# Edge-key equality masks in the `counts` phase moved from ScalarE to GpSimd, with the semaphores and scratch buffers reworked to match

A Trainium2 kernel in raw Bass, reviewed for correctness before it was run.

## The reference

~~~python
import numpy as np
import jax
import jax.numpy as jnp
def _softmax(x, axis=-1):
    return jax.nn.softmax(x, axis=axis)
def _gelu(x):
    return jax.nn.gelu(x, approximate=True)
def _silu(x):
    return jax.nn.silu(x)
def _sigmoid(x):
    return jax.nn.sigmoid(x)
def _layernorm(x, axis=-1, eps=1e-05):
    m = jnp.mean(x, axis=axis, keepdims=True)
    v = jnp.var(x, axis=axis, keepdims=True)
    return (x - m) / jnp.sqrt(v + eps)
def _scatter_add(tgt, idx, src, axis=0):
    return tgt.at[idx].add(src)
def _segment_sum(src, seg, n):
    return jax.ops.segment_sum(src, seg, n)
kernel_name = 'mk_gnn_preln_d4_gnn_r32_ed919b'
def setup_inputs(seed: int=0):
    np.random.seed(seed)
    _w = jnp.asarray
    def _rec_inputs():
        import jax
        import jax.numpy as jnp
        _gk = jax.random.key(seed)
        x = -0.0003713 + 1 * jax.random.normal(jax.random.fold_in(_gk, 1), (3125, 128), jnp.float32)
        src = jax.random.randint(jax.random.fold_in(_gk, 2), (50000,), 0, 3125, jnp.int32)
        dst = jax.random.randint(jax.random.fold_in(_gk, 3), (50000,), 0, 3125, jnp.int32)
        _o = jnp.argsort(dst, stable=True)
        src = src[_o]
        dst = dst[_o]
        edge_weight = jax.random.uniform(jax.random.fold_in(_gk, 13), (50000,), jnp.float32, 0.0, 0.999998)
        return (x, src, dst, edge_weight)
    x, src, dst, edge_weight = _rec_inputs()
    def _L0_gnn_setup():
        import jax, jax.numpy as jnp
        import numpy as np
        N = 3125
        E = 50000
        D_IN = 128
        D_OUT = 128
        ALPHA = 0.2
        EPS = 1e-08
        key = jax.random.key(seed)
        kx, kr, kc, kW, ka = jax.random.split(key, 5)
        x = jax.random.normal(kx, (N, D_IN), dtype=jnp.float32)
        row = jax.random.randint(kr, (E,), 0, N)
        col = jax.random.randint(kc, (E,), 0, N)
        stdv_w = 1.0 / np.sqrt(D_OUT)
        W = jax.random.uniform(kW, (D_IN, D_OUT), jnp.float32, -stdv_w, stdv_w)
        stdv_a = 1.0 / np.sqrt(2 * D_OUT)
        a = jax.random.uniform(ka, (2 * D_OUT, 1), jnp.float32, -stdv_a, stdv_a)
        return {'x': x, 'row': row, 'col': col, 'W': W, 'a': a}
    _L0_gnn_all = _L0_gnn_setup()
    _L0_gnn_in = {k: v for k, v in _L0_gnn_all.items() if k in ('W', 'a')}
    del _L0_gnn_all
    def _L1_gnn_setup():
        import jax, jax.numpy as jnp
        import numpy as np
        N_NODES, N_EDGES, D, N_LAYERS = (50000, 25000, 128, 3)
        LN_EPS = 1e-05
        def _layer_norm(h):
            mu = jnp.mean(h, axis=-1, keepdims=True)
            var = jnp.var(h, axis=-1, keepdims=True)
            return (h - mu) * jax.lax.rsqrt(var + LN_EPS)
        key = jax.random.key(seed)
        k0, k1, k2 = jax.random.split(key, 3)
        x = jax.random.normal(k0, (N_NODES, D), dtype=jnp.float32)
        edge_index = jax.random.randint(k1, (2, N_EDGES), 0, N_NODES, dtype=jnp.int64)
        W = jax.random.normal(k2, (N_LAYERS, D, D), dtype=jnp.float32) * (1.0 / np.sqrt(D))
        b = jnp.zeros((N_LAYERS, D), dtype=jnp.float32)
        return {'x': x, 'edge_index': edge_index, 'W': W, 'b': b}
    _L1_gnn_all = _L1_gnn_setup()
    _L1_gnn_in = {k: v for k, v in _L1_gnn_all.items() if k in ('W', 'b')}
    del _L1_gnn_all
    def _L2_gnn_setup():
        import jax, jax.numpy as jnp
        import numpy as np
        N = 3125
        E = 50000
        ANN = 128
        HID = 128
        S = ANN + HID
        L = 5
        MLP_H = 256
        OUT = 128
        def _forward(x, edge_index, W, w_ih, w_hh, b_ih, b_hh, l0_w, l0_b, l1_w, l1_b):
            n = x.shape[0]
            s = W.shape[-1]
            src, dst = (edge_index[0], edge_index[1])
            h = jnp.pad(x, ((0, 0), (0, s - x.shape[-1])))
            def step(h, Wl):
                m = h @ Wl
                agg = jax.ops.segment_sum(m[src], dst, num_segments=n)
                gi = agg @ w_ih.T + b_ih
                gh = h @ w_hh.T + b_hh
                ir, iz, in_ = jnp.split(gi, 3, axis=-1)
                hr, hz, hn = jnp.split(gh, 3, axis=-1)
                r = jax.nn.sigmoid(ir + hr)
                z = jax.nn.sigmoid(iz + hz)
                ng = jnp.tanh(in_ + r * hn)
                h_new = (1.0 - z) * ng + z * h
                return (h_new, None)
            h, _ = jax.lax.scan(step, h, W)
            cat = jnp.concatenate([h, x], axis=-1)
            y = jax.nn.relu(cat @ l0_w.T + l0_b)
            y = jax.nn.relu(y @ l1_w.T + l1_b)
            return y
        key = jax.random.key(seed)
        ks = jax.random.split(key, 12)
        sc = 0.05
        return {'x': jax.random.normal(ks[0], (N, ANN), dtype=jnp.float32), 'edge_index': jax.random.randint(ks[1], (2, E), 0, N, dtype=jnp.int64), 'W': jax.random.normal(ks[2], (L, S, S), dtype=jnp.float32) * sc, 'w_ih': jax.random.normal(ks[3], (3 * S, S), dtype=jnp.float32) * sc, 'w_hh': jax.random.normal(ks[4], (3 * S, S), dtype=jnp.float32) * sc, 'b_ih': jax.random.normal(ks[5], (3 * S,), dtype=jnp.float32) * sc, 'b_hh': jax.random.normal(ks[6], (3 * S,), dtype=jnp.float32) * sc, 'l0_w': jax.random.normal(ks[7], (MLP_H, S + ANN), dtype=jnp.float32) * sc, 'l0_b': jax.random.normal(ks[8], (MLP_H,), dtype=jnp.float32) * sc, 'l1_w': jax.random.normal(ks[9], (OUT, MLP_H), dtype=jnp.float32) * sc, 'l1_b': jax.random.normal(ks[10], (OUT,), dtype=jnp.float32) * sc}
    _L2_gnn_all = _L2_gnn_setup()
    _L2_gnn_in = {k: v for k, v in _L2_gnn_all.items() if k in ('W', 'w_ih', 'w_hh', 'b_ih', 'b_hh', 'l0_w', 'l0_b', 'l1_w', 'l1_b')}
    del _L2_gnn_all
    def _L3_gnn_setup():
        import jax, jax.numpy as jnp
        import numpy as np
        N = 3125
        D = 128
        E = 18750
        key = jax.random.key(seed)
        k = jax.random.split(key, 7)
        x = jax.random.normal(k[0], (N, D), dtype=jnp.float32)
        edge_index = jax.random.randint(k[1], (2, E), 0, N, dtype=jnp.int32)
        edge_weight = jax.random.uniform(k[2], (E,), dtype=jnp.float32)
        s = 1.0 / np.sqrt(D)
        W1 = jax.random.uniform(k[3], (D, D), minval=-s, maxval=s, dtype=jnp.float32)
        b1 = jax.random.uniform(k[4], (D,), minval=-s, maxval=s, dtype=jnp.float32)
        W2 = jax.random.uniform(k[5], (D, D), minval=-s, maxval=s, dtype=jnp.float32)
        b2 = jax.random.uniform(k[6], (D,), minval=-s, maxval=s, dtype=jnp.float32)
        return {'x': x, 'edge_index': edge_index, 'edge_weight': edge_weight, 'W1': W1, 'b1': b1, 'W2': W2, 'b2': b2}
    _L3_gnn_all = _L3_gnn_setup()
    _L3_gnn_in = {k: v for k, v in _L3_gnn_all.items() if k in ('W1', 'b1', 'W2', 'b2')}
    del _L3_gnn_all
    return {'x': x, 'src': src, 'dst': dst, 'edge_weight': edge_weight, 'L0_gnn_W': _L0_gnn_in['W'], 'L0_gnn_a': _L0_gnn_in['a'], 'L1_gnn_W': _L1_gnn_in['W'], 'L1_gnn_b': _L1_gnn_in['b'], 'L2_gnn_W': _L2_gnn_in['W'], 'L2_gnn_w_ih': _L2_gnn_in['w_ih'], 'L2_gnn_w_hh': _L2_gnn_in['w_hh'], 'L2_gnn_b_ih': _L2_gnn_in['b_ih'], 'L2_gnn_b_hh': _L2_gnn_in['b_hh'], 'L2_gnn_l0_w': _L2_gnn_in['l0_w'], 'L2_gnn_l0_b': _L2_gnn_in['l0_b'], 'L2_gnn_l1_w': _L2_gnn_in['l1_w'], 'L2_gnn_l1_b': _L2_gnn_in['l1_b'], 'L3_gnn_W1': _L3_gnn_in['W1'], 'L3_gnn_b1': _L3_gnn_in['b1'], 'L3_gnn_W2': _L3_gnn_in['W2'], 'L3_gnn_b2': _L3_gnn_in['b2']}
def reference(x, src, dst, edge_weight, L0_gnn_W, L0_gnn_a, L1_gnn_W, L1_gnn_b, L2_gnn_W, L2_gnn_w_ih, L2_gnn_w_hh, L2_gnn_b_ih, L2_gnn_b_hh, L2_gnn_l0_w, L2_gnn_l0_b, L2_gnn_l1_w, L2_gnn_l1_b, L3_gnn_W1, L3_gnn_b1, L3_gnn_W2, L3_gnn_b2):
    import jax
    import jax.numpy as jnp
    def _L0_gnn_ref(x, row, col, W, a):
        import jax, jax.numpy as jnp
        import numpy as np
        N = 3125
        E = 50000
        D_IN = 128
        D_OUT = 128
        ALPHA = 0.2
        EPS = 1e-08
        h = x @ W
        n = x.shape[0]
        s_src = h @ a[:D_OUT, 0]
        s_dst = h @ a[D_OUT:, 0]
        e = s_src[row] + s_dst[col]
        e = jnp.where(e > 0, e, ALPHA * e)
        row_max = jax.ops.segment_max(e, row, num_segments=n)
        e_exp = jnp.exp(e - row_max[row])
        row_sum = jax.ops.segment_sum(e_exp, row, num_segments=n)
        row_sum = jnp.maximum(row_sum, EPS)
        att = e_exp / row_sum[row]
        h_prime = jax.ops.segment_sum(att[:, None] * h[col], row, num_segments=n)
        return jax.nn.elu(h_prime)
    def _L1_gnn_ref(x, edge_index, W, b):
        import jax, jax.numpy as jnp
        import numpy as np
        N_NODES, N_EDGES, D, N_LAYERS = (50000, 25000, 128, 3)
        LN_EPS = 1e-05
        def _layer_norm(h):
            mu = jnp.mean(h, axis=-1, keepdims=True)
            var = jnp.var(h, axis=-1, keepdims=True)
            return (h - mu) * jax.lax.rsqrt(var + LN_EPS)
        N = x.shape[0]
        loop = jnp.arange(N, dtype=edge_index.dtype)
        src = jnp.concatenate([edge_index[0], loop])
        dst = jnp.concatenate([edge_index[1], loop])
        deg = jax.ops.segment_sum(jnp.ones_like(src, dtype=x.dtype), dst, num_segments=N)
        dinv = jnp.where(deg > 0, jax.lax.rsqrt(jnp.maximum(deg, 1.0)), 0.0)
        norm = dinv[src] * dinv[dst]
        for l in range(N_LAYERS):
            x_raw = x
            h = x @ W[l]
            msg = h[src] * norm[:, None]
            agg = jax.ops.segment_sum(msg, dst, num_segments=N) + b[l]
            h = jax.nn.relu(agg)
            h = _layer_norm(h)
            x = h + x_raw
        return x
    def _L2_gnn_ref(x, edge_index, W, w_ih, w_hh, b_ih, b_hh, l0_w, l0_b, l1_w, l1_b):
        import jax, jax.numpy as jnp
        import numpy as np
        N = 3125
        E = 50000
        ANN = 128
        HID = 128
        S = ANN + HID
        L = 5
        MLP_H = 256
        OUT = 128
        def _forward(x, edge_index, W, w_ih, w_hh, b_ih, b_hh, l0_w, l0_b, l1_w, l1_b):
            n = x.shape[0]
            s = W.shape[-1]
            src, dst = (edge_index[0], edge_index[1])
            h = jnp.pad(x, ((0, 0), (0, s - x.shape[-1])))
            def step(h, Wl):
                m = h @ Wl
                agg = jax.ops.segment_sum(m[src], dst, num_segments=n)
                gi = agg @ w_ih.T + b_ih
                gh = h @ w_hh.T + b_hh
                ir, iz, in_ = jnp.split(gi, 3, axis=-1)
                hr, hz, hn = jnp.split(gh, 3, axis=-1)
                r = jax.nn.sigmoid(ir + hr)
                z = jax.nn.sigmoid(iz + hz)
                ng = jnp.tanh(in_ + r * hn)
                h_new = (1.0 - z) * ng + z * h
                return (h_new, None)
            h, _ = jax.lax.scan(step, h, W)
            cat = jnp.concatenate([h, x], axis=-1)
            y = jax.nn.relu(cat @ l0_w.T + l0_b)
            y = jax.nn.relu(y @ l1_w.T + l1_b)
            return y
        return _forward(x, edge_index, W, w_ih, w_hh, b_ih, b_hh, l0_w, l0_b, l1_w, l1_b)
    def _L3_gnn_ref(x, edge_index, edge_weight, W1, b1, W2, b2):
        import jax, jax.numpy as jnp
        import numpy as np
        N = 3125
        D = 128
        E = 18750
        row, col = (edge_index[0], edge_index[1])
        msgs = edge_weight[:, None] * x[row]
        agg = jax.ops.segment_sum(msgs, col, num_segments=x.shape[0])
        h = (agg + x) @ W1.T + b1 + agg * x @ W2.T + b2
        out = jax.nn.leaky_relu(h, negative_slope=0.2)
        return out
    edge_index = jnp.stack([src, dst])
    h = jnp.maximum(_layernorm(x, axis=-1), 0.0)
    x = x + _L0_gnn_ref(h, src, dst, L0_gnn_W, L0_gnn_a)
    h = jnp.maximum(_layernorm(x, axis=-1), 0.0)
    x = x + _L1_gnn_ref(h, edge_index, L1_gnn_W, L1_gnn_b)
    h = jnp.maximum(_layernorm(x, axis=-1), 0.0)
    x = x + _L2_gnn_ref(h, edge_index, L2_gnn_W, L2_gnn_w_ih, L2_gnn_w_hh, L2_gnn_b_ih, L2_gnn_b_hh, L2_gnn_l0_w, L2_gnn_l0_b, L2_gnn_l1_w, L2_gnn_l1_b)
    h = jnp.maximum(_layernorm(x, axis=-1), 0.0)
    x = x + _L3_gnn_ref(h, edge_index, edge_weight, L3_gnn_W1, L3_gnn_b1, L3_gnn_W2, L3_gnn_b2)
    return x
_drawn_inputs = setup_inputs
def setup_inputs(seed=0):
    import zlib
    import numpy as np
    out = dict(_drawn_inputs(seed))
    spreads = {'L1_gnn_b': (0.0, 0.1)}
    factors = {'L0_gnn_a': 4.663,
     'L2_gnn_b_ih': 2.756,
     'L2_gnn_b_hh': 3.807,
     'L2_gnn_l0_b': 8.0,
     'L2_gnn_l1_b': 3.418,
     'L3_gnn_b1': 7.652,
     'L3_gnn_b2': 7.212}
    for name, (base, spread) in spreads.items():
        noise = np.random.default_rng([zlib.crc32(name.encode()), seed]).standard_normal(out[name].shape)
        drawn = base * np.exp(spread * noise) if base else spread * noise
        out[name] = jnp.asarray(drawn.astype(out[name].dtype))
    for name, factor in factors.items():
        out[name] = (out[name] * factor).astype(out[name].dtype)
    return out
~~~

## The kernel before

This version passed the check below.

Parts that the change does not touch are left out, as marked.

~~~python
import concourse.bass as bass
from concourse import mybir
from concourse.alu_op_type import AluOpType as ALU
from contextlib import ExitStack
N, D, E = 3125, 128, 50000
P = 125
T = N // P
CH = 500
NQ = CH // P
NC = N // CH
SC = NC + 1
LANE = 128
ET = -(-E // LANE)
EG = 4
WIN = 512 // T
NW = -(-N // WIN)
WC = WIN * T
SB = -(-NW * 4 // LANE)
ROUND = 1.5 * 2.0 ** 23
S2 = 256
GL, CL = 5, 3
GATES = 3 * S2
UP = 256.0
EPS = 1e-5
ALPHA = 0.2
BIG = 60000.0
SPAN = 4
STEP = 4
PAD_SRC, PAD_DST = N + 1, -2
BATCH = 5
NBATCH = 2 * -(-ET // (2 * BATCH))
MERGE = (NW - 1) // STEP
assert (NW - 1) % STEP == 0 and NBATCH == 2 * MERGE + 2 and NBATCH * BATCH <= EG * LANE
ZF = MERGE
ZN = 490
ZW = 4 * ZN
TABLE = ZF * LANE * ZW
DUMP = N * N + 8192
FAR = 1000.0
RAISE = 100000.0
# ... lines 41 to 43 left out
ACT = mybir.ActivationFunctionType
X = mybir.AxisListType.X
def gnn_kernel(nc, x, src, dst, ew, aW, aA, cW, cB, gW, wih, whh, bih, bhh, l0w, l0b, l1w, l1b,
               w1, b1, w2, b2, out):
    ctx = ExitStack()
    def dram(name, shape, dt=f32):
        return nc.dram_tensor(name, shape, dt).ap()
    WT = dram("WT", (TABLE, 1))
# ... lines 52 to 54 left out
    VD = dram("VD", (GL, LANE, 2 * GATES))
# ... lines 56 to 68 left out
    with ctx:
        def sem(name):
            return ctx.enter_context(nc.semaphore(name))
        banks = ctx.enter_context(nc.psum_tensor("banks", [128, 8, 512], f32))
        PS = [banks[:, i, :] for i in range(8)]
        big = ctx.enter_context(nc.sbuf_tensor("big", [128, T * N // 2 + 1], f32))
        A = big[:].bitcast(f16)[0:P, 0:T * N].rearrange("p (t n) -> p t n", n=N)
        with ExitStack() as c:
            def sb(name, shape, dt=f32):
                return c.enter_context(nc.sbuf_tensor(name, shape, dt))
# ... lines 79 to 117 left out
def prepare(nc, sem, PS, big, edges, x, src, dst, ew, aW, aA, gW, wih, whh, l0w, l1w, w1, w2,
            keyD, csD, VD, whhD, l0D, l1D, w12D, xhD):
    with ExitStack() as c:
# ... lines 121 to 166 left out
        V = sb("V", [128, 2, 2 * GATES])
# ... lines 168 to 173 left out
        ABC, EDGES, CS, CAND, ROWS, LESS, VAR, PAIR = range(1, 9)
# ... lines 175 to 186 left out
        HALF = 2 * GATES // 4
        with nc.Block() as block:
            @block.gpsimd
            def _(pool):
                nc.gpsimd.memset(ei[:, 0], PAD_SRC).then_inc(padded, 1)
                nc.gpsimd.memset(ei[:, 1], PAD_DST).then_inc(padded, 1)
# ... lines 193 to 205 left out
                nc.gpsimd.memset(ident[:], 0.0).then_inc(made, 1)
                pool.wait_ge(made, 8)
                nc.gpsimd.affine_select(out=ident[:], in_=ident[:], compare_op=ALU.not_equal, fill=1.0,
                                        base=0, pattern=[[-1, 128]], channel_multiplier=1).then_inc(made, 1)
                pool.wait_ge(dve_did, CAND)
                nc.gpsimd.partition_all_reduce(red[:].rearrange("p a w -> p (a w)"), cand[:].rearrange("p a w -> p (a w)"), 128,
                                               bass.bass_isa.ReduceOp.max).then_inc(red_r, 1)
                pool.wait_ge(dve_did, ROWS)
                pool.wait_ge(cs_out, 16)
                for b in range(SB):
                    nc.gpsimd.indirect_dma_start(out=gath[:, b].rearrange("p a e -> p (a e)"), out_offset=None, in_=csD,
                                                 in_offset=bass.IndirectOffsetOnAxis(ap=tilei[:, b:b + 1], axis=0)).then_inc(gathered, 16)
                pool.wait_ge(gathered, 16 * SB)
            @block.sync
            def _(sp):
# ... lines 221 to 228 left out
                sp.wait_ge(dve_did, EDGES)
                sp.dma_start(keyD.rearrange("(g t) e -> t g e", g=EG), key[:]).then_inc(outs, 16)
                sp.wait_ge(dve_did, CS)
                sp.dma_start(csD.rearrange("(g t) e -> t g e", g=EG), cs[:].rearrange("t g a e -> t g (a e)")).then_inc(cs_out, 16)
                sp.wait_ge(dve_did, PAIR)
                sp.dma_start(xhD, pair[:]).then_inc(outs, 16)
                sp.wait_ge(w_c, len(jobs))
                for d_, s_ in ((whhD, whhT), (l0D, l0T), (l1D, l1T), (w12D, w12T)):
                    sp.dma_start(d_, s_[:].rearrange("p a b -> p (a b)")).then_inc(outs, 16)
                sp.wait_ge(outs, 16 * 6)
            @block.tensor
            def _(pe):
# ... lines 241 to 289 left out
            def _(act):
# ... lines 291 to 300 left out
                for i, (nat, tr, b, a, m) in enumerate(jobs):
                    act.wait_ge(w_t, i + 1)
                    nc.scalar.copy(tr[:, b, a * 128:(a + m) * 128], PS[i % 6][:, 0:m * 128]).then_inc(w_c, 1)
                act.wait_ge(dve_did, VAR)
                act.wait_ge(made, 1)
                nc.scalar.activation(st[:, 1, :], st[:, 0, :], ACT.Sqrt, bias=eps[0:P, :], scale=1.0 / D).then_inc(root_r, 1)
                for i in range(4 * GL):
                    l, j = i // 4, i % 4
# ... lines 309 to 320 left out
            def _(dve):
                n = [0]
                def done(ins):
                    n[0] += 1
                    ins.then_inc(chain, 1)
                    dve.wait_ge(chain, n[0])
                V_ = nc.vector
                dve.wait_ge(loaded, 16 * 9)
# ... lines 329 to 418 left out
                dve.wait_ge(u_t, 1)
                done(V_.tensor_copy(uT[:].rearrange("p h d -> p (h d)"), PS[0][0:P, 0:256]))
                for h, to in enumerate((scol, tcol)):
                    done(V_.tensor_tensor(xn[:], sq[:], uT[:, h:h + 1, :].to_broadcast([P, T, D]), ALU.mult))
                    done(V_.tensor_reduce(to[:], xn[:], X, ALU.add))
                for b in range(SB):
                    dve.wait_ge(gath_t, b + 1)
                    V_.tensor_copy(wcol[:, :, b * LANE:(b + 1) * LANE],
                                   PS[6 + b % 2][:, 0:256].rearrange("p (a r) -> p a r", a=2)).then_inc(gath_c, 1)
def counts(nc, sem, PS, banks, A, edges, keyD, scatD, WT, colD, rowD):
    with ExitStack() as c:
        def sb(name, shape, dt=f32):
            return c.enter_context(nc.sbuf_tensor(name, shape, dt))
        comb, sib, keyc, wc, wp, rank, wcol, visits, tcol, scol, ident = (
            edges[n] for n in ("comb", "sib", "keyc", "wc", "wp", "rank", "wcol", "visits", "tcol", "scol", "ident"))
        pairs = sb("pairs", [128, WC], f16)
        nodes = sb("nodes", [128, P], f16)
        first = sb("first", [128, NW])
        OHP = SPAN * WC
        wide = sb("wide", [128, OHP + 2 * BATCH * LANE])
        ohp = wide[:, 0:OHP].bitcast(f16).rearrange("p (h s n) -> p h s n", h=2, s=SPAN)
        krow = wide[:, OHP:].rearrange("p (h q e) -> p h q e", h=2, q=BATCH)
        acc = wide[0:P, 0:N]
        ohs = sb("ohs", [128, 2, SPAN, P], f16)
        gap = sb("gap", [128, BATCH, LANE])
        eq = sb("eq", [128, 2, BATCH, LANE], bf16)
        kcol = sb("kcol", [128, 2, BATCH])
        onef = sb("onef", [128, 1])
        oneh = sb("oneh", [P, 1], f16)
        dump = sb("dump", [128, 1])
        identh = sb("identh0", [128, 128], f16)
        far = sb("far", [128, 1])
        nzb = sb("nz", [128, SC, CH], f16)
        nz = nzb[0:P]
        zero = nzb[:].rearrange("p b n -> p (b n)").bitcast(f32)[:, 0:ZN].rearrange("p (o z) -> p o z", o=1)
        col = sb("col", [P, 4, T])
        root = sb("root", [P, 3, T])
        top = sb("top", [P, 3, T])
        srows = sb("srows", [T, 2, P])
        thr = sb("thr", [128, 1])
        scat = wcol[:].rearrange("p a r -> p (a r)").bitcast(i32)[:, 0:NBATCH * 2 * BATCH].rearrange("p (b k q) -> p b k q", k=2, q=BATCH)
        names = ("set", "oh_made", "win_r", "win_out", "x_made", "x_prod", "x_added", "k0", "k1", "gap_r", "eq_r",
                 "eq_used", "tp_r", "nz_r", "acc_r", "acc_x", "root_r", "outs", "chain",
                 "kcol_r", "zeros", "tick", "dve_did", "pe_did")
        (set_, oh_made, win_r, win_out, x_made, x_prod, x_added, k0, k1, gap_r, eq_r,
         eq_used, tp_r, nz_r, acc_r, acc_x, root_r,
         outs, chain, kcol_r, zeros, tick, dve_did, pe_did) = (sem("w_" + n) for n in names)
        k_in = (k0, k1)
        SCAT, TOPS, DEGREES, COLS, ROWS = 2, 3, 4, 5, 6
        DEG_T, ROWS_T = 1, SC + 2
        W = [CH] * NC + [N - NC * CH]
        NSET = 9
        sums = banks[:, 4:8, :].rearrange("p b (t k) -> p (b t) k", k=4)
        assert NBATCH * BATCH <= 512
        LAST = N - (NW - 1) * WIN
        def windows(eng, window, merge=None, ahead=0):
            for b in range(ahead):
                merge(0, b)
            with eng.Fori(0, MERGE) as i:
                for j in range(STEP):
                    window(i * STEP + j, WIN, j)
                    if merge and j % 2:
                        b = j // 2 + ahead
                        merge(i + b // 2, b % 2)
            window(NW - 1, LAST, 0)
            if merge:
                for h in range(ahead, 2):
                    merge(MERGE, h)
        def rest(eng, window):
            end = eng.value_load(visits[0:1, 3, 0:1], min_val=1, max_val=NW - 1)
            with eng.Fori(0, end) as w:
                window(w, WIN)
            window(NW - 1, LAST)
        def span(eng, w):
            at = bass.ds(w, 1)
            return (eng.value_load(visits[0:1, 0, at], min_val=0, max_val=(ET + 3) * NW),
                    eng.value_load(visits[0:1, 1, at], min_val=1, max_val=(ET + 3) * NW))
        with nc.Block() as block:
            @block.gpsimd
            def _(pool):
                g = nc.gpsimd
                g.iota(pairs[:], [[1, WC]], base=0, channel_multiplier=0, allow_small_or_imprecise_dtypes=True).then_inc(set_, 1)
                g.iota(nodes[:], [[1, P]], base=0, channel_multiplier=0, allow_small_or_imprecise_dtypes=True).then_inc(set_, 1)
                g.iota(first[:], [[-WC, NW]], base=0, channel_multiplier=0, allow_small_or_imprecise_dtypes=True).then_inc(set_, 1)
                g.iota(dump[:], [[0, 1]], base=DUMP, channel_multiplier=1, allow_small_or_imprecise_dtypes=True).then_inc(set_, 1)
                g.memset(onef[:], 1.0).then_inc(set_, 1)
                g.memset(oneh[:], 1.0).then_inc(set_, 1)
                g.memset(zero, 0.0).then_inc(set_, 1)
                g.memset(far[:], BIG).then_inc(set_, 1)
                g.memset(identh[:], 0.0).then_inc(set_, 1)
                pool.wait_ge(set_, NSET)
                g.affine_select(out=identh[:], in_=identh[:], compare_op=ALU.not_equal, fill=1.0,
                                base=0, pattern=[[-1, 128]], channel_multiplier=1).then_inc(set_, 1)
                pool.wait_ge(set_, NSET + 1)
            @block.sync
            def _(sp):
                sp.wait_ge(set_, NSET)
                def keys(b, h):
                    sp.wait_ge(gap_r, b + 1)
                    rows = keyD[bass.ds(b * BATCH, BATCH), :].rearrange("(o t) e -> o (t e)", o=1)
                    sp.dma_start(krow[:, h].rearrange("p t e -> p (t e)"), rows.to_broadcast([128, BATCH * LANE])).then_inc(k_in[h], 16)
                with sp.Fori(0, MERGE) as i:
                    for h in range(2):
                        keys(2 * i + h, h)
                    sp.dma_start(WT[bass.ds(i * (LANE * ZW), LANE * ZW), :].rearrange("(p a w) o -> p a (w o)", p=LANE, w=ZN),
                                 zero.to_broadcast([128, ZW // ZN, ZN])).then_inc(zeros, 16)
                for h in range(2):
                    keys(2 * MERGE + h, h)
                sp.wait_ge(dve_did, SCAT)
                sp.dma_start(scatD.rearrange("b p c -> p b c"), scat.rearrange("p b k q -> p b (k q)")).then_inc(outs, 16)
                sp.wait_ge(dve_did, COLS)
                sp.dma_start(colD, col[:].rearrange("p a t -> p (a t)")).then_inc(outs, 16)
                sp.wait_ge(dve_did, ROWS)
                sp.dma_start(rowD.rearrange("h (k p) -> k h p", p=P), srows[:]).then_inc(outs, 16)
                sp.wait_ge(outs, 48)
                sp.wait_ge(zeros, 16 * ZF)
            @block.vector
            def _(dve):
                V_ = nc.vector
                dve.wait_ge(set_, NSET + 1)
                def window(w, n, j):
                    dve.wait_ge(win_r, w + 1)
                    V_.tensor_tensor(ohs[:, j % 2], nodes[:, None, :].to_broadcast([128, SPAN, P]),
                                     wcol[:, 1, bass.ds(w * SPAN, SPAN)][:, :, None].to_broadcast([128, SPAN, P]), ALU.is_equal)
                    for k in range(SPAN):
                        last = V_.tensor_scalar(ohp[:, j % 2, k], pairs[:], wcol[:, 0, bass.ds(w * SPAN + k, 1)], None, ALU.is_equal)
                    last.then_inc(oh_made, 1)
                windows(dve, window)
                dve.wait_ge(win_out, NW + 4)
                dve.wait_ge(win_r, NW + 2)
                def more(w, n):
                    v0, v1 = span(dve, w)
                    off = dve.value_load(visits[0:1, 2, bass.ds(w, 1)], min_val=0, max_val=ET + SPAN + int(RAISE))
                    with dve.Fori(v0, v1) as v:
                        t = nc.s_assert_within(v + off - int(RAISE), 0, EG * LANE - 1, skip_runtime_bounds_check_because=
                                               "the table of visits keeps to the edge tiles")
                        V_.tensor_scalar(ohs[:, 0, 0], nodes[:], sib[:, bass.ds(t, 1)], None, ALU.is_equal)
                        V_.tensor_scalar(ohp[:, 0, 0], pairs[:], first[:, bass.ds(w, 1)], comb[:, bass.ds(t, 1)],
                                         ALU.subtract, ALU.is_equal).then_inc(x_made, 1)
                        dve.wait_ge(x_prod, v + 1)
                        dve.sem_inc(tick, 1)
                        part = A[:, :, bass.ds(w * WIN, n)]
                        V_.tensor_tensor(part, part, PS[0][0:P, 0:n * T].rearrange("p (n a) -> p a n", a=T), ALU.add).then_inc(x_added, 1)
                        dve.wait_ge(x_added, v + 1)
                rest(dve, more)
                n = [0]
                def done(ins):
                    n[0] += 1
                    ins.then_inc(chain, 1)
                    dve.wait_ge(chain, n[0])
                nt = NBATCH * BATCH
                dve.wait_ge(eq_used, NBATCH + 2)
                bq = lambda a: a.rearrange("p (b q) -> p b q", q=BATCH)
                V_.tensor_reduce(scat[:, :, 1, :].bitcast(f32), sums[:, 0:nt, 0:3].rearrange("p (b q) k -> p b q k", q=BATCH),
# ... lines 573 to 575 left out
                done(V_.scalar_tensor_tensor(wc[:, 0:nt], sums[:, 0:nt, 3], thr[:], wc[:, 0:nt], ALU.is_gt, ALU.mult))
                V_.tensor_tensor(scat[:, :, 0, :], bq(wc[:, 0:nt]), bq(keyc[:, 0:nt]), ALU.add).then_inc(dve_did, 1)
                dve.wait_ge(dve_did, SCAT)
                V_.memset(acc, 1e30).then_inc(acc_r, SC)
                with dve.Fori(0, T) as j:
                    for b in range(SC):
                        part = acc[:, b * CH:b * CH + W[b]]
# ... lines 583 to 585 left out
                for b in range(SC):
                    dve.wait_ge(pe_did, 1 + b + 1)
                    k = W[b] // P
                    V_.tensor_reduce(top[:, 0, b * NQ:b * NQ + k], PS[b][0:P, 0:W[b]].rearrange("p (k q) -> p k q", k=k), X, ALU.min).then_inc(acc_x, 1)
                dve.wait_ge(acc_x, SC)
                done(V_.tensor_tensor(top[:, 1, :], scol[:], top[:, 0, :], ALU.subtract))
                done(V_.scalar_tensor_tensor(top[:, 2, :], top[:, 1, :], ALPHA, top[:, 1, :], ALU.mult, ALU.max))
                V_.tensor_tensor(top[:, 0, :], scol[:], top[:, 2, :], ALU.subtract)
                done(V_.scalar_tensor_tensor(top[:, 1, :], scol[:], ALPHA, top[:, 2, :], ALU.mult, ALU.subtract))
                V_.tensor_copy(col[:, 0, :], tcol[:]).then_inc(dve_did, 1)
                V_.tensor_scalar(col[:, 1, :], tcol[:], ALPHA, None, ALU.mult)
                dve.wait_ge(pe_did, DEG_T)
                done(V_.tensor_scalar(root[:, 0, :], PS[7][0:P, 0:T], 1.0, None, ALU.add))
                V_.tensor_copy(root[:, 1, :], root[:, 0, :]).then_inc(dve_did, 1)
                dve.wait_ge(root_r, 1)
                done(V_.reciprocal(root[:, 2, :], root[:, 1, :]))
                newton(V_, done, root[:, 2, :], root[:, 0, :], root[:, 1, :])
                V_.tensor_scalar(col[:, 3, :], root[:, 2, :], UP, None, ALU.mult)
                V_.tensor_copy(col[:, 2, :], root[:, 2, :]).then_inc(dve_did, 1)
                dve.wait_ge(pe_did, ROWS_T)
                V_.tensor_copy(srows[:], PS[0][0:T, 0:256].rearrange("p (h c) -> p h c", h=2)[:, :, 0:P]).then_inc(dve_did, 1)
            @block.scalar
            def _(act):
                act.wait_ge(set_, NSET + 1)
                act.sem_inc(win_out, 4)
                act.sem_inc(nz_r, SC)
                act.sem_inc(gap_r, 2)
                def window(w, n, j):
                    act.wait_ge(win_r, w + 3)
                    nc.scalar.copy(A[:, :, bass.ds(w * WIN, n)], PS[j][0:P, 0:n * T].rearrange("p (n a) -> p a n", a=T)).then_inc(win_out, 1)
                def merge(i, h):
                    b = 2 * i + h
                    nc.scalar.copy(kcol[:, h, :], keyc[:, bass.ds(b * BATCH, BATCH)]).then_inc(kcol_r, 1)
                    act.wait_ge(k_in[h], 16 * i + 16)
                    act.wait_ge(kcol_r, b + 1)
                    act.sem_inc(tick, 1)
                    for q in range(BATCH):
                        last = nc.scalar.activation(gap[:, q], krow[:, h, q], ACT.Square, bias=kcol[:, h, q:q + 1], scale=-1.0)
                    last.then_inc(gap_r, 1)
                    act.wait_ge(gap_r, b + 3)
                    act.wait_ge(eq_used, b + 1)
                    nc.scalar.activation(eq[:, h], gap[:], ACT.Relu, bias=onef[:], scale=-2.0).then_inc(eq_r, 1)
                windows(act, window, merge, ahead=1)
                act.wait_ge(zeros, 16 * ZF)
                with act.Fori(0, T) as j:
                    for b in range(SC):
                        act.wait_ge(tp_r, SC * j + b + 1)
                        act.wait_ge(acc_r, SC * j + b + 1)
                        nc.scalar.activation(nz[:, b, 0:W[b]], PS[b][0:P, 0:W[b]], ACT.Relu, scale=-BIG, bias=far[0:P, :]).then_inc(nz_r, 1)
                act.wait_ge(dve_did, DEGREES)
                nc.scalar.activation(root[:, 1, :], root[:, 1, :], ACT.Sqrt).then_inc(root_r, 1)
            @block.tensor
            def _(pe):
                pe.sem_inc(win_r, 2)
                pe.sem_inc(eq_used, 2)
                pe.wait_ge(set_, NSET + 1)
                def window(w, n, j):
                    pe.wait_ge(win_out, w + 1)
                    pe.wait_ge(oh_made, w + 1)
                    for k in range(SPAN):
                        last = nc.tensor.matmul(PS[j][0:P, 0:WC], ohs[:, j % 2, k], ohp[:, j % 2, k], start=(k == 0), stop=(k == SPAN - 1))
                    last.then_inc(win_r, 1)
                def merge(i, h):
                    b = 2 * i + h
                    pe.wait_ge(eq_r, b + 1)
                    for q in range(BATCH):
                        t = bass.ds(b * BATCH + q, 1)
                        last = nc.tensor.matmul(sums[:, t, :].rearrange("p o k -> p (o k)"), eq[:, h, q], wp[:, t, :].rearrange("p o k -> p (o k)"),
                                                start=True, stop=True)
                    last.then_inc(eq_used, 1)
                windows(pe, window, merge)
                def more(w, n):
                    v0, v1 = span(pe, w)
                    with pe.Fori(v0, v1) as v:
                        pe.wait_ge(x_made, v + 1)
                        nc.tensor.matmul(PS[0][0:P, 0:WC], ohs[:, 0, 0], ohp[:, 0, 0], start=True, stop=True).then_inc(x_prod, 1)
                rest(pe, more)
                pe.wait_ge(dve_did, SCAT)
                with pe.Fori(0, T) as j:
                    for b in range(SC):
                        pe.wait_ge(nz_r, SC * j + b + 1)
                        for q in range(W[b] // P):
                            a = b * NQ + q
                            tile = A[:, a, bass.ds(j * P, P)]
                            nc.tensor.matmul(PS[7][0:P, bass.ds(j, 1)], tile, oneh[:], start=(a == 0), stop=(a == T - 1))
                            last = nc.tensor.matmul(PS[b][0:P, q * P:(q + 1) * P], tile, identh[0:P, 0:P], start=True, stop=True)
                        last.then_inc(tp_r, 1)
                pe.sem_inc(pe_did, 1)
                pe.wait_ge(acc_r, SC * T + SC)
                for b in range(SC):
                    for k in range(W[b] // P):
                        last = nc.tensor.transpose(PS[b][0:P, k * P:(k + 1) * P], acc[:, b * CH + k * P:b * CH + (k + 1) * P], ident[0:P, 0:P])
                    last.then_inc(pe_did, 1)
                pe.wait_ge(dve_did, TOPS)
                for h in range(2):
                    last = nc.tensor.transpose(PS[0][0:T, h * 128:h * 128 + P], top[:, h, :], ident[0:P, 0:P])
                last.then_inc(pe_did, 1)
class Done:
    def __init__(self, eng, sem):
        self.eng, self.sem, self.n = eng, sem, 0
    def __call__(self, ins, start=None):
        self.n += 1
        ins.then_inc(self.sem, 1)
        self.eng.wait_ge(self.sem, self.n if start is None else start + self.n)
def scatter(nc, pool, sems, scat, scatD, WT, first, end):
    got, added, landed = sems
    with pool.Fori(first, end) as b:
        pool.dma_start(scat[:], scatD[bass.ds(b, 1)].rearrange("o p c -> (o p) c")).then_inc(got, 16)
        pool.wait_ge(got, 16 * b + 16)
        pool.sem_inc(landed, 1)
        for q in range(BATCH):
            nc.gpsimd.indirect_dma_start(out=WT, out_offset=bass.IndirectOffsetOnAxis(ap=scat[:, q:q + 1], axis=0),
                                         in_=scat[:, BATCH + q:BATCH + q + 1].bitcast(f32), in_offset=None,
                                         compute_op=ALU.add).then_inc(added, 16)
            pool.wait_ge(added, 16 * (BATCH * b + q + 1))
            pool.sem_inc(landed, 1)
def layers(nc, sem, PS, big, A, x, aW, cW, cB, bih, bhh, l0b, l1b, b1, b2, out, WT, scatD, VD, whhD, l0D, l1D, w12D,
           rowD, xhD, xh1D, x1D, x2D, colD, hnD, hTD, xhTD):
    with ExitStack() as c:
        def sb(name, shape, dt=f32):
            return c.enter_context(nc.sbuf_tensor(name, shape, dt))
# ... lines 707 to 731 left out
def attention(nc, sem, PS, x, aW, rowD, xhD, xh1D, x1D, colD, A, ident, identh, col, scat, scat_sems, scatD, WT):
    with ExitStack() as c:
        def sb(name, shape, dt=f32):
            return c.enter_context(nc.sbuf_tensor(name, shape, dt))
        UN = 5
# ... lines 737 to 746 left out
        W = sb("aWs", [128, D])
# ... lines 748 to 772 left out
        with nc.Block() as block:
# ... lines 774 to 793 left out
            @block.gpsimd
            def _(pool):
                nc.gpsimd.memset(ones[:], 1.0).then_inc(made, 1)
                nc.gpsimd.memset(ident[:], 0.0).then_inc(made, 1)
                nc.gpsimd.memset(identh[:], 0.0).then_inc(made, 1)
                pool.wait_ge(made, 3)
                for m in (ident, identh):
                    nc.gpsimd.affine_select(out=m[:], in_=m[:], compare_op=ALU.not_equal, fill=1.0,
# ... lines 802 to 804 left out
            def _(act):
                act.wait_ge(loaded, 48)
                def body(ch, w):
                    k = w // P
                    act.wait_ge(sr_in, 16 * ch + 16)
                    def lift(m, j, i, g):
                        act.wait_ge(pl_r, m + 1)
                        nc.scalar.activation(z[:, i, 0:w], sr[:, 1, 0:w], ACT.Identity, bias=col[:, 1, bass.ds(j, 1)]).then_inc(a_r, 1)
                    def expo(m, j, i, g):
                        act.wait_ge(z_r, m + 1)
                        nc.scalar.activation(z[:, i, 0:w], z[:, i, 0:w], ACT.Exp).then_inc(e_r, 1)
                    def high(m, j, i, g):
                        act.wait_ge(p_r, m + 1 + 2 * UN)
                        act.wait_ge(cell_r, m - 1 + 2 * UN)
                        nc.scalar.copy(ph[:, i % 3, 0, 0:w], z[:, i, 0:w]).then_inc(ph_r, 1)
                    cells(act, ch, [lift, expo, high], 2)
                    act.sem_inc(sr_free, 1)
# ... lines 822 to 862 left out
            def _(dve):
                V_ = nc.vector
# ... lines 865 to 869 left out
                def body(ch, w):
# ... lines 871 to 885 left out
                    K_ = 17
                    n0 = done.n
                    def dn(ins):
                        done.n += 1
                        ins.then_inc(chain, 1)
                        dve.wait_ge(chain, ch * K_ + done.n - n0)
                    dn(V_.tensor_scalar(inv[:, 0:w], PS[1][:, 0:w], 1e-8, None, ALU.max))
                    dn(V_.reciprocal(inv[:, 0:w], inv[:, 0:w]))
# ... lines 894 to 913 left out
def convolutions(nc, sem, PS, cW, cB, scat, scat_sems, scatD, WT, xh1D, x1D, x2D, hnD, hTD, xhTD, A, ident, identh, col):
    with ExitStack() as c:
        def sb(name, shape, dt=f32):
            return c.enter_context(nc.sbuf_tensor(name, shape, dt))
        xr = sb("xr", [P, T, D])
        G = sb("G1", [P, 2, T, 2, D], f16)
        F = G[:].rearrange("p a t h d -> p (a t h d)").bitcast(f32).rearrange("p (a t d) -> p a t d", a=2, t=T)
# ... lines 921 to 924 left out
        W = sb("cWs", [128, CL, D])
# ... lines 926 to 953 left out
        with nc.Block() as block:
            @block.gpsimd
            def _(pool):
                nc.gpsimd.memset(zt[:], 0.0).then_inc(zset, 1)
                scatter(nc, pool, scat_sems, scat, scatD, WT, SPLIT0, SPLIT)
            @block.sync
            def _(sp):
                sp.dma_start(xr[:], xh1D).then_inc(loaded, 16)
                sp.dma_start(W[:], cW.rearrange("l p d -> p l d")).then_inc(loaded, 16)
                sp.dma_start(bias[:], cB.rearrange("(o l) d -> o l d", o=1).to_broadcast([P, CL, D])).then_inc(loaded, 16)
                sp.wait_ge(zset, 1)
                sp.dma_start(hTD[:, 1, :].rearrange("p (t n) -> p t n", n=P), zt[:].to_broadcast([128, T, P])).then_inc(z_out, 16)
# ... lines 966 to 1018 left out
            def _(act):
                def step(l, ch, w, s):
                    k = w // P
                    act.wait_ge(agg_r, s + 1)
                    act.wait_ge(o_r, s + 1)
                    nc.scalar.activation(aT[:, 0:w], PS[0][:, 0:w], ACT.Copy, scale=1.0 / UP).then_inc(aT_r, 1)
                    act.wait_ge(var_r, s + 1)
                    nc.scalar.activation(st[:, 3, 0:k], st[:, 2, 0:k], ACT.Sqrt).then_inc(root_r, 1)
# ... lines 1027 to 1032 left out
                def after(ch, w, par, c):
                    act.wait_ge(tr_r, ch + 2)
                    act.wait_ge(hs_out[par], 32 * c + 32)
                    nc.scalar.copy(hs[:, par, 0:w], PS[2 + par][:, 0:w]).then_inc(hs_r, 1)
                last(act, body, after)
            @block.vector
            def _(dve):
                V_ = nc.vector
# ... lines 1041 to 1084 left out
                K_, KL = 17, 31
# ... lines 1086 to 1106 left out
def gru(nc, sem, PS, bih, bhh, scat, scat_sems, scatD, WT, VD, whhD, hnD, hTD, A, ident):
    with ExitStack() as c:
        def sb(name, shape, dt=f32):
            return c.enter_context(nc.sbuf_tensor(name, shape, dt))
        G = sb("G2", [P, T, 2, S2], f16)
        V = sb("V2", [128, 2, GATES])
        U = sb("U2", [128, 2, GATES])
        aT = sb("aT2", [128, 2, CH])
        H = sb("H2", [128, 2, CH])
        HL = sb("HL2", [128, 2, P])
        HN = sb("HN2", [128, 2, CH])
# ... lines 1118 to 1125 left out
        KEPT = (NC - 1) * NQ
        assert NC % 2 == 0
        def run(eng, sums, gates, late, copy=lambda *a: None, end=lambda l: None):
            def layer(l, halves):
                s = l * SC
# ... lines 1131 to 1153 left out
        SUMS = ((PS[0], PS[1]), (PS[7], PS[1]))
# ... lines 1155 to 1158 left out
        with nc.Block() as block:
            @block.gpsimd
            def _(pool):
                scatter(nc, pool, scat_sems, scat, scatD, WT, SPLIT, NBATCH)
            @block.sync
# ... lines 1164 to 1263 left out
            def _(act):
                act.wait_ge(bs_r, 1)
                act.sem_inc(r_r, 1)
                def high(l, ch, w, s, hf):
# ... lines 1268 to 1275 left out
                    nc.scalar.activation(to, PS[6][0:P, 0:k * 128].rearrange("p (k d) -> p k d", k=k),
                                         ACT.Copy, scale=UP).then_inc(hi_r, 1)
                def copy(l, ch, w, s, halves, par):
                    first = isinstance(ch, int) and ch == 0
                    if first and halves == 2:
# ... lines 1281 to 1283 left out
                    for half in range(halves):
                        nc.scalar.activation(aT[:, half, 0:w], SUMS[par][half][:, 0:w], ACT.Copy, scale=1.0 / UP).then_inc(aT_r, 2 // halves)
                def gates(l, ch, w, s, halves, par):
                    act.wait_ge(hn_out, 32 * s + 32)
                    act.wait_ge(tr_r, 2 * s + 1)
                    for hf in range(2):
                        m = 2 * s + hf
                        act.wait_ge(r_g, m + 1)
                        nc.scalar.activation(HN[:, hf, 0:w], PS[2][:, 0:w], ACT.Sigmoid, bias=bs[:, hf:hf + 1]).then_inc(r_r, 1)
                        act.wait_ge(z_g, m + 4)
                        nc.scalar.activation(PS[5][:, 0:w], PS[5][:, 0:w], ACT.Sigmoid, bias=bs[:, 2 + hf:3 + hf]).then_inc(z_r, 1)
                        act.wait_ge(u2, m + 1)
                        nc.scalar.activation(HN[:, hf, 0:w], HN[:, hf, 0:w], ACT.Tanh, bias=bi[:, 4 + hf:5 + hf]).then_inc(n_r, 1)
                    high(l, ch, w, s, 0)
                def late(l, ch, w, s):
# ... lines 1299 to 1302 left out
            def _(dve):
                V_ = nc.vector
# ... lines 1305 to 1347 left out
def tail(nc, sem, PS, big, l0b, l1b, b1, b2, out, WT, l0D, l1D, w12D, x2D, hTD, xhTD):
    with ExitStack() as c:
        sb = pieces(big)
        RING = 5
# ... lines 1352 to 1377 left out
        with nc.Block() as block:
            @block.gpsimd
            def _(pool):
                nc.gpsimd.memset(ident[:], 0.0).then_inc(made, 1)
                pool.wait_ge(made, 1)
                nc.gpsimd.affine_select(out=ident[:], in_=ident[:], compare_op=ALU.not_equal, fill=1.0,
                                        base=0, pattern=[[-1, 128]], channel_multiplier=1).then_inc(made, 1)
            @block.sync
            def _(sp):
# ... lines 1387 to 1399 left out
                for ch in range(SC):
                    sp.wait_ge(o_r, ch + 1)
                    k = wid(ch) // P
                    sp.dma_start(ot[:, ch * NQ:ch * NQ + k, :], o[:, ch % 2, 0:k, :]).then_inc(outs[ch % 2], 16)
                sp.wait_ge(out0, 16 * (SC - SC // 2))
                sp.wait_ge(out1, 16 * (SC // 2))
            @block.scalar
            def _(act):
# ... lines 1408 to 1411 left out
                def root(ch):
                    act.wait_ge(var_r, ch + 1)
                    tiles = slice(ch * NQ, ch * NQ + wid(ch) // P)
                    nc.scalar.activation(st[:, 3, tiles], st[:, 2, tiles], ACT.Sqrt).then_inc(root_r, 1)
                def copy(ch):
                    w = wid(ch)
                    act.wait_ge(t2, ch + 1)
                    nc.scalar.copy(x3T[:, ch * CH:ch * CH + w], PS[6 + ch % 2][:, 0:w]).then_inc(t2c, 1)
                for ch in range(SC):
                    w = wid(ch)
# ... lines 1422 to 1430 left out
                    if ch:
                        act.wait_ge(tr, ch)
                    nc.scalar.activation(y1[:, 0:w], PS[2][:, 0:w], ACT.Relu, bias=bl1[:, 0:1]).then_inc(a1, 1)
                    if ch:
                        copy(ch - 1)
# ... lines 1436 to 1497 left out
            def _(dve):
                V_ = nc.vector
# ... lines 1500 to 1516 left out
                def finish(ch):
                    k = wid(ch) // P
                    dve.wait_ge(o_g, ch + 1)
                    if ch >= 2:
                        dve.wait_ge(outs[ch % 2], 16 * (ch // 2))
                    v = o[:, ch % 2, 0:k, :]
                    V_.tensor_tensor(v, PS[ch][0:P, 0:k * D].rearrange("p (k d) -> p k d", d=D), bb[:, 0:1, :].to_broadcast([P, k, D]), ALU.add).then_inc(o1, 1)
# ... lines 1524 to 1537 left out
_INS = ['x', 'src', 'dst', 'edge_weight', 'L0_gnn_W', 'L0_gnn_a', 'L1_gnn_W', 'L1_gnn_b', 'L2_gnn_W',
        'L2_gnn_w_ih', 'L2_gnn_w_hh', 'L2_gnn_b_ih', 'L2_gnn_b_hh', 'L2_gnn_l0_w', 'L2_gnn_l0_b',
        'L2_gnn_l1_w', 'L2_gnn_l1_b', 'L3_gnn_W1', 'L3_gnn_b1', 'L3_gnn_W2', 'L3_gnn_b2']
def kernel(**inputs):
# ... lines 1542 to 1547 left out
    for name in _INS:
        a = _np.ascontiguousarray(inputs[name])
        arrays[f"in_{name}_dram"] = a
        args.append(nc.dram_tensor(f"in_{name}_dram", a.shape, _mybir.dt.from_np(a.dtype), kind="ExternalInput").ap())
    args.append(nc.dram_tensor("out_0_dram", (N, D), f32, kind="ExternalOutput").ap())
# ... lines 1553 to 1556 left out
~~~

## The change

The merge step of `counts` builds, for each batch of five edge tiles, a 0/1 mask of equal keys that TensorE multiplies with `wp`. ScalarE made this mask in two passes (a Square of the difference, then a Relu) with a copied bias column, while it also evacuated the windows. The new code lets the idle GpSimd engine make the mask with one `is_equal` per tile, reading `keyc` directly as the per-partition scalar. `gap`, `kcol`, `onef`, `gap_r` and `kcol_r` disappear, and `eq_r`, started at 2, now serves both as "key rows free" for SP and "mask ready" for TensorE.

~~~diff
--- before.py
+++ after.py
@@ -439,12 +439,9 @@
         ohp = wide[:, 0:OHP].bitcast(f16).rearrange("p (h s n) -> p h s n", h=2, s=SPAN)
         krow = wide[:, OHP:].rearrange("p (h q e) -> p h q e", h=2, q=BATCH)
         acc = wide[0:P, 0:N]
         ohs = sb("ohs", [128, 2, SPAN, P], f16)
-        gap = sb("gap", [128, BATCH, LANE])
         eq = sb("eq", [128, 2, BATCH, LANE], bf16)
-        kcol = sb("kcol", [128, 2, BATCH])
-        onef = sb("onef", [128, 1])
         oneh = sb("oneh", [P, 1], f16)
         dump = sb("dump", [128, 1])
         identh = sb("identh0", [128, 128], f16)
         far = sb("far", [128, 1])
@@ -456,19 +453,19 @@
         top = sb("top", [P, 3, T])
         srows = sb("srows", [T, 2, P])
         thr = sb("thr", [128, 1])
         scat = wcol[:].rearrange("p a r -> p (a r)").bitcast(i32)[:, 0:NBATCH * 2 * BATCH].rearrange("p (b k q) -> p b k q", k=2, q=BATCH)
-        names = ("set", "oh_made", "win_r", "win_out", "x_made", "x_prod", "x_added", "k0", "k1", "gap_r", "eq_r",
+        names = ("set", "oh_made", "win_r", "win_out", "x_made", "x_prod", "x_added", "k0", "k1", "eq_r",
                  "eq_used", "tp_r", "nz_r", "acc_r", "acc_x", "root_r", "outs", "chain",
-                 "kcol_r", "zeros", "tick", "dve_did", "pe_did")
-        (set_, oh_made, win_r, win_out, x_made, x_prod, x_added, k0, k1, gap_r, eq_r,
+                 "zeros", "tick", "dve_did", "pe_did")
+        (set_, oh_made, win_r, win_out, x_made, x_prod, x_added, k0, k1, eq_r,
          eq_used, tp_r, nz_r, acc_r, acc_x, root_r,
-         outs, chain, kcol_r, zeros, tick, dve_did, pe_did) = (sem("w_" + n) for n in names)
+         outs, chain, zeros, tick, dve_did, pe_did) = (sem("w_" + n) for n in names)
         k_in = (k0, k1)
         SCAT, TOPS, DEGREES, COLS, ROWS = 2, 3, 4, 5, 6
         DEG_T, ROWS_T = 1, SC + 2
         W = [CH] * NC + [N - NC * CH]
-        NSET = 9
+        NSET = 8
         sums = banks[:, 4:8, :].rearrange("p b (t k) -> p (b t) k", k=4)
         assert NBATCH * BATCH <= 512
         LAST = N - (NW - 1) * WIN
         def windows(eng, window, merge=None, ahead=0):
@@ -500,22 +497,34 @@
                 g.iota(pairs[:], [[1, WC]], base=0, channel_multiplier=0, allow_small_or_imprecise_dtypes=True).then_inc(set_, 1)
                 g.iota(nodes[:], [[1, P]], base=0, channel_multiplier=0, allow_small_or_imprecise_dtypes=True).then_inc(set_, 1)
                 g.iota(first[:], [[-WC, NW]], base=0, channel_multiplier=0, allow_small_or_imprecise_dtypes=True).then_inc(set_, 1)
                 g.iota(dump[:], [[0, 1]], base=DUMP, channel_multiplier=1, allow_small_or_imprecise_dtypes=True).then_inc(set_, 1)
-                g.memset(onef[:], 1.0).then_inc(set_, 1)
                 g.memset(oneh[:], 1.0).then_inc(set_, 1)
                 g.memset(zero, 0.0).then_inc(set_, 1)
                 g.memset(far[:], BIG).then_inc(set_, 1)
                 g.memset(identh[:], 0.0).then_inc(set_, 1)
                 pool.wait_ge(set_, NSET)
                 g.affine_select(out=identh[:], in_=identh[:], compare_op=ALU.not_equal, fill=1.0,
                                 base=0, pattern=[[-1, 128]], channel_multiplier=1).then_inc(set_, 1)
                 pool.wait_ge(set_, NSET + 1)
+                pool.sem_inc(eq_r, 2)
+                def merge(i, h):
+                    b = 2 * i + h
+                    pool.wait_ge(k_in[h], 16 * i + 16)
+                    pool.wait_ge(eq_used, b + 1)
+                    for q in range(BATCH):
+                        last = g.tensor_scalar(eq[:, h, q], krow[:, h, q], keyc[:, bass.ds(b * BATCH + q, 1)], None, ALU.is_equal)
+                    last.then_inc(eq_r, 1)
+                with pool.Fori(0, MERGE) as i:
+                    for h in range(2):
+                        merge(i, h)
+                for h in range(2):
+                    merge(MERGE, h)
             @block.sync
             def _(sp):
                 sp.wait_ge(set_, NSET)
                 def keys(b, h):
-                    sp.wait_ge(gap_r, b + 1)
+                    sp.wait_ge(eq_r, b + 1)
                     rows = keyD[bass.ds(b * BATCH, BATCH), :].rearrange("(o t) e -> o (t e)", o=1)
                     sp.dma_start(krow[:, h].rearrange("p t e -> p (t e)"), rows.to_broadcast([128, BATCH * LANE])).then_inc(k_in[h], 16)
                 with sp.Fori(0, MERGE) as i:
                     for h in range(2):
@@ -608,25 +617,12 @@
             def _(act):
                 act.wait_ge(set_, NSET + 1)
                 act.sem_inc(win_out, 4)
                 act.sem_inc(nz_r, SC)
-                act.sem_inc(gap_r, 2)
                 def window(w, n, j):
                     act.wait_ge(win_r, w + 3)
                     nc.scalar.copy(A[:, :, bass.ds(w * WIN, n)], PS[j][0:P, 0:n * T].rearrange("p (n a) -> p a n", a=T)).then_inc(win_out, 1)
-                def merge(i, h):
-                    b = 2 * i + h
-                    nc.scalar.copy(kcol[:, h, :], keyc[:, bass.ds(b * BATCH, BATCH)]).then_inc(kcol_r, 1)
-                    act.wait_ge(k_in[h], 16 * i + 16)
-                    act.wait_ge(kcol_r, b + 1)
-                    act.sem_inc(tick, 1)
-                    for q in range(BATCH):
-                        last = nc.scalar.activation(gap[:, q], krow[:, h, q], ACT.Square, bias=kcol[:, h, q:q + 1], scale=-1.0)
-                    last.then_inc(gap_r, 1)
-                    act.wait_ge(gap_r, b + 3)
-                    act.wait_ge(eq_used, b + 1)
-                    nc.scalar.activation(eq[:, h], gap[:], ACT.Relu, bias=onef[:], scale=-2.0).then_inc(eq_r, 1)
-                windows(act, window, merge, ahead=1)
+                windows(act, window)
                 act.wait_ge(zeros, 16 * ZF)
                 with act.Fori(0, T) as j:
                     for b in range(SC):
                         act.wait_ge(tp_r, SC * j + b + 1)
@@ -646,9 +642,9 @@
                         last = nc.tensor.matmul(PS[j][0:P, 0:WC], ohs[:, j % 2, k], ohp[:, j % 2, k], start=(k == 0), stop=(k == SPAN - 1))
                     last.then_inc(win_r, 1)
                 def merge(i, h):
                     b = 2 * i + h
-                    pe.wait_ge(eq_r, b + 1)
+                    pe.wait_ge(eq_r, b + 3)
                     for q in range(BATCH):
                         t = bass.ds(b * BATCH + q, 1)
                         last = nc.tensor.matmul(sums[:, t, :].rearrange("p o k -> p (o k)"), eq[:, h, q], wp[:, t, :].rearrange("p o k -> p (o k)"),
                                                 start=True, stop=True)
~~~

## The check

The check is the build for the chip, then a run in the instruction-level simulator with its race detector on. The run must end, and the outputs must be finite and agree with the reference within bounds. The ways it can end:

A. it passes
B. a data race: two accesses to the same memory (SBUF, PSUM or DRAM) that nothing orders, a PSUM bank conflict among them
C. a semaphore race: a wait that different increments can meet, or an increment or clear that is not ordered with a wait and can change what the wait sees
D. deadlock or hang: instructions wait on each other for ever, whether the build finds the cycle, the simulator stops, or the run times out
E. NaN or inf turns up in an output or on the way
F. wrong values: finite, but they differ from the reference by more than the check allows
G. a read of memory that was never written or still holds another tile's data, or an access out of bounds
H. the build refuses the kernel: no space, an operand or instruction that the hardware rules do not allow, or a check of the builder such as low-precision accumulation
I. the chip stops the program with an error

## The review, before the run

**Constants.** WIN = 20, NW = 157, MERGE = 39 and NBATCH = 80. GpSimd runs 39 × 2 + 2 = 80 merges, SP issues 80 key loads, and TensorE runs 78 merges in its loop plus 2 after it. The three counts agree.

**`krow` (two halves).** The SP DMA writes it and GpSimd now reads it.
- Write to read: `pool.wait_ge(k_in[h], 16 * i + 16)`. Each half has its own semaphore and at most one load in flight, so the 16s cannot mix.
- Reuse: `sp.wait_ge(eq_r, b + 1)`. Since `eq_r` starts at 2, load b needs merges 0..b-2 finished, and b-2 is the last user of that half. Loads 0 and 1 pass on the initial 2.

**`eq` (two halves).** GpSimd writes and TensorE reads.
- Ready: `pe.wait_ge(eq_r, b + 3)` is the initial 2 plus merges 0..b. The old `b + 1` was right only when `eq_r` began at 0, and it was moved correctly.
- Reuse: `pool.wait_ge(eq_used, b + 1)`, with `eq_used` starting at 2, means TensorE finished merges 0..b-2.

**`eq_r` increments.** All come from GpSimd: a sequencer increment of 2, then one per merge. The first merge cannot complete before the 2, because its keys load only after it. The removed `gap_r` had this same form on ScalarE.

**Only the fifth instruction increments.** Four `tensor_scalar` calls per merge carry no semaphore. Every Pool compute op whose increments are visible in the earlier code carries its own. The Trainium skill's GPSIMD reference says a core starts the next instruction after its own share of the previous one, and completion needs all eight cores. Completion of the fifth therefore covers the earlier four. No GpSimd instruction here reads what another one of the loop wrote, the five of a merge write disjoint slices, and an `eq` half is overwritten only behind the `eq_used` wait, so the missing barrier between cores does not matter. This spot deserves the least trust, as it depends on the race detector treating GpSimd like the other engines.

**Missing `tick`.** The ScalarE merge did `act.sem_inc(tick, 1)` after its first two waits, and `scatter` on GpSimd has a similar `landed`. The new loop has none. The TensorE window (two register-valued waits, several instructions, one increment) and the `nz` loop on ScalarE pass without one, so it does not look necessary.

**`acc` aliasing `wide`.** `acc` covers columns 0..3124, and `krow` begins at 2000. DVE's memset follows `dve.wait_ge(eq_used, NBATCH + 2)`. The chain is DMA, `k_in`, GpSimd, `eq_r`, TensorE, `eq_used`, DVE, so it covers both the last GpSimd read and the last load.

**`nz` aliasing `zero`.** `act.wait_ge(zeros, 16 * ZF)` is still there. ScalarE reaches it sooner, but its first `nz` write also waits for `tp_r`, which follows `SCAT`.

**PSUM.** GpSimd touches none. Windows use banks 0–3 and `sums` uses banks 4–7, with their ordering unchanged.

**Deadlock.** SP waits for GpSimd two merges back. GpSimd waits for SP's current load and TensorE two merges back. TensorE waits for GpSimd's current merge, and no window wait depends on a merge outside TensorE's own order. ScalarE no longer takes part. There is no cycle.

**Setup count.** Four iotas plus `oneh`, `zero`, `far` and `identh` make 8, which is the new `NSET`; `affine_select` makes 9. The semaphore names and the unpacked tuple both have 22 entries in the same order.

**Values.** Keys stay below 9.77 million, below 2^24, so fp32 holds them exactly. The old Relu(1 − 2·gap²) gave 1 at gap 0 and 0 for any gap of at least 1, which is what `is_equal` gives. 0 and 1 are exact in bf16.

**Shapes and legality.** `krow[:, h, q]` and `eq[:, h, q]` are [128, 128]; `keyc[:, bass.ds(b * BATCH + q, 1)]` is [128, 1], with top column 399 as before. DVE already uses a register-indexed scalar in the same call form. What remains is `keyc`'s dtype, declared in omitted lines (its sum with `wc` suggests fp32), and acceptance of this op on GpSimd. No visible line still uses the removed names.

Chances: A 0.84, B 0.05, C 0.02, D 0.02, E 0.01, F 0.02, G 0.01, H 0.03, I 0.00.

Forecast: A.

## The result

The version passed the check.

## An earlier try

An earlier version of this change was refused by the build:

~~~text
AssertionError: tensor_tensor on nc.gpsimd: is_equal with in0 dt.float32, in1 dt.float32 and out dt.bfloat16 has no Pool-engine datapath: with a floating-point out the Pool engine runs only pow, or add, subtract and mult on floating-point inputs (neuron-cc: NCC_IBIR766 "the Pool engine only supports pow/add/subtract/mult for float TensorTensor", or NCC_IXCG966 / NCC_IXCG083 when in0 is a 32- or 64-bit integer); use nc.vector.tensor_tensor
  line 95, in gnn_kernel: counts(nc, sem, PS, banks, A, edges, keyD, scatD, WT, colD, rowD)
  line 494, in counts: @block.gpsimd
  line 518, in _: merge(i, h)
  line 514, in merge: g.tensor_tensor(eq[:, h], krow[:, h], keyc[:, bass.ds(b * BATCH, BATCH)][:, :, None].to_broadcast([128, BATCH, LANE]),
~~~

From that version to this one:

~~~diff
--- before.py
+++ after.py
@@ -505,20 +505,21 @@
                 pool.wait_ge(set_, NSET)
                 g.affine_select(out=identh[:], in_=identh[:], compare_op=ALU.not_equal, fill=1.0,
                                 base=0, pattern=[[-1, 128]], channel_multiplier=1).then_inc(set_, 1)
                 pool.wait_ge(set_, NSET + 1)
                 pool.sem_inc(eq_r, 2)
                 def merge(i, h):
                     b = 2 * i + h
                     pool.wait_ge(k_in[h], 16 * i + 16)
                     pool.wait_ge(eq_used, b + 1)
-                    g.tensor_tensor(eq[:, h], krow[:, h], keyc[:, bass.ds(b * BATCH, BATCH)][:, :, None].to_broadcast([128, BATCH, LANE]),
-                                    ALU.is_equal).then_inc(eq_r, 1)
+                    for q in range(BATCH):
+                        last = g.tensor_scalar(eq[:, h, q], krow[:, h, q], keyc[:, bass.ds(b * BATCH + q, 1)], None, ALU.is_equal)
+                    last.then_inc(eq_r, 1)
                 with pool.Fori(0, MERGE) as i:
                     for h in range(2):
                         merge(i, h)
                 for h in range(2):
                     merge(MERGE, h)
             @block.sync
             def _(sp):
                 sp.wait_ge(set_, NSET)
                 def keys(b, h):
~~~

## Which parts matter

Each of these was run through the same check:

- the change without its part at lines 460 to 470 (from `names = ("set", "oh_made", "win_r", "win_out", "x_made", "x_prod", "x_`) of the kernel before: deadlocked ("DeadlockException: Deadlock detected! / simulate(): machine quiescent with 5 timeline(s) still parked — deadlock: /   core 0 I-1235: parked on SemWait { wait: SyncWait { sync_type: semaphore, id: 122, ant_name: Some("w_set"), wait_mode: sem_ge_imm, wait_value: Some(10), wait_reg: None }, receive_overhead_ns: 4 }")

## Why

**Setup count.** Removing the `onef` memset leaves four iotas and four memsets before the GpSimd wait, so `NSET = 8` matches. `affine_select` brings `set_` to 9, which is `NSET + 1`.

The run without the part at lines 460 to 470 confirms this. There `NSET` stays 9 while the code gives 8 increments. In code order, GpSimd issues its eight increments, then reaches `pool.wait_ge(set_, NSET)`, and only after that the `affine_select` that would give the next increment. GpSimd therefore waits for an increment that stands behind its own wait. SP also waits for 9. DVE, ScalarE and TensorE wait for 10, the value in the printed `w_set` park. Five parked timelines fit five engines, although the message prints only one and does not name its engine.

**The operation on GpSimd.** The earlier try used one `g.tensor_tensor(..., ALU.is_equal)` with fp32 inputs and a bf16 output. The build refused it as having no Pool-engine datapath. Five `g.tensor_scalar(..., ALU.is_equal)` calls with the key column as a per-partition scalar passed both build and simulation. The instruction form decides here, since `krow`, `eq` and the comparison are the same.

**`eq_r` with two readers.** It starts at 2 by `pool.sem_inc(eq_r, 2)` and gains one per merge. SP's `sp.wait_ge(eq_r, b + 1)` lets loads 0 and 1 pass. Load b then needs merge b-2, the last reader of that half of `krow`.

TensorE's `pe.wait_ge(eq_r, b + 3)` needs the initial 2 plus merges 0 to b. Had `b + 1` been kept, the initial 2 alone would satisfy TensorE's first two waits, whether or not a mask had been written (not run). Without the initial 2, load 0 would wait for merge 0. Merge 0 first waits for load 0 through `pool.wait_ge(k_in[h], 16 * i + 16)`, so the two would block each other (not run).

**`eq` reuse.** `pool.wait_ge(eq_used, b + 1)`, with `eq_used` starting at 2, holds GpSimd until TensorE has finished merge b-2 on the same half.

**One increment for five writes.** `last.then_inc(eq_r, 1)` sits only on the fifth `tensor_scalar`. The race detector accepted this, so the simulator treats the earlier four as covered. The five write disjoint slices, and none reads another's output.

**Aliases.** `acc` overlaps `krow`: its columns 0 to 3124 reach into `krow`'s columns 2000 to 3279 of `wide`. DVE's memset follows `dve.wait_ge(eq_used, NBATCH + 2)`, which follows the last mask and so the last `krow` read. ScalarE no longer runs merges before the `nz` loop, but `act.wait_ge(zeros, 16 * ZF)` still keeps its writes behind the DMAs that read `zero`.

**Values.** For integer keys below 2^24, `is_equal` and the old Relu(1 − 2·gap²) both give exactly 1 or 0. `N * N` is 9,765,625, inside that bound. The line that forms the keys is not printed, but the passing outputs agree.

**What the evidence does not settle.** No run isolates the `b + 3` shift, the initial 2 or the single increment. The purpose of `tick` is not shown. The pass shows only that this GpSimd loop runs without one.

## On a chip

The simulator pass leaves open whether, on silicon, the fifth Pool instruction's completion always means that the writes of the four before it have landed. The Trainium skill's GPSIMD reference says completion waits for all eight cores and that the cores are not synchronised between instructions; that the earlier writes are covered is an inference from each core running its own share in order. Nothing shown is a chip run.

## The review in hindsight

The forecast was right. The deciding step was recounting every semaphore whose starting value or set of increments changed: `eq_r` as "the initial 2 plus merges 0..b", and the setup count, "Four iotas plus `oneh`, `zero`, `far` and `identh` make 8". The run with the old `NSET` deadlocked on `w_set`, so the second count was load-bearing.

The weakest point is the weighing. On legality the review cited "DVE already uses a register-indexed scalar in the same call form". That speaks for the addressing but says nothing about whether GpSimd has a datapath for `is_equal` on floats. The earlier try shows that this was a live risk of the move: the `tensor_tensor` form of the same comparison was refused. The code before the change shows GpSimd doing iotas, memsets, `affine_select`, a reduction and DMAs, and no `tensor_scalar` or `tensor_tensor` in the printed lines. The review did name "acceptance of this op on GpSimd" as remaining, but gave the build 0.03 and put least trust in the single increment, which held.

## What to carry to other kernels

When work moves to another engine, check that the target engine supports the exact instruction form, operation and dtypes. Here the builder refused `tensor_tensor` with `is_equal` on GpSimd and accepted `tensor_scalar` with it. When a setup instruction that carries an increment is deleted, recount every wait on that semaphore, because one stale total parked five timelines. When two semaphores are merged into one with a nonzero start, rework each reader's threshold from that start.
